# Two-pass graph network: edge messages summed per node, with node MLPs

A Trainium2 kernel in raw Bass, and a series of changes to it. Each change is traced through the code, then its result is given.

Edges are handled in G groups of eight 128-edge tiles, taken as four pairs, and the messages live in the 16 slots of `m_all`. For each pair the Pool queue gathers source rows by indirect DMA, raising `m_in[s]` by 16 per tile. The vector and scalar engines add the edge term and apply Relu in the first pass or Gelu in the second, and the tensor engine sums the rows by destination with a 0/1 selection matrix. The sums are copied out, turned and added into `acc`, while the node stages of each chunk are interleaved at steps fixed by tables such as `LAST_A` and `LAST_B`. Counting semaphores order the queues, and message slots, `zc_sb` buffers and PSUM banks are reused only behind them.

## The inputs

The reference program's inputs, by name, type and shape:

~~~text
x: float32 [6250, 256]
src: int32 [106250]
dst: int32 [106250]
edge_attr_256: float32 [106250, 256]
L0_gnn_W1: float32 [256, 256]
L0_gnn_b1: float32 [256]
L0_gnn_W2: float32 [256, 256]
L0_gnn_b2: float32 [256]
L0_gnn_bn1_gamma: float32 [256]
L0_gnn_bn1_beta: float32 [256]
L0_gnn_bn1_mean: float32 [256]
L0_gnn_bn1_var: float32 [256]
L0_gnn_bn2_gamma: float32 [256]
L0_gnn_bn2_beta: float32 [256]
L0_gnn_bn2_mean: float32 [256]
L0_gnn_bn2_var: float32 [256]
L1_gnn_W1m: float32 [256, 256]
L1_gnn_b1m: float32 [256]
L1_gnn_W2m: float32 [256, 256]
L1_gnn_b2m: float32 [256]
L1_gnn_W1u: float32 [256, 512]
L1_gnn_b1u: float32 [512]
L1_gnn_W2u: float32 [512, 256]
L1_gnn_b2u: float32 [256]
L1_gnn_gamma: float32 [256]
L1_gnn_beta: float32 [256]
~~~

## The kernel

This version passes the check below. Parts that the changes do not touch are left out, as marked.

~~~python
from collections import namedtuple
from contextlib import ExitStack
import numpy as np
import concourse.bass as bass
from concourse import mybir
ALU = mybir.AluOpType
ACT = mybir.ActivationFunctionType
AX_X = mybir.AxisListType.X
F32 = mybir.dt.float32
F32R = mybir.dt.float32r
I32 = mybir.dt.int32
P = 128
D = 256
KD = D // P
TILES = 8
PAIRS = TILES // 2
GROUP = TILES * P
WIN = 80
CHUNK = 242
BLK = 2
ROUND = 16
PER_ROUND = ROUND // PAIRS
ERING = 8
AHEAD = 3
ZBANKS = 4
EPS = 1e-5
OUTSIDE = -1.0e6
RSQRT_GUESS = 1597463007.0
VT = ["L0_b1", "L0_b2", "bn1_gamma", "bn1_beta", "bn1_mean", "bn1_var",
      "bn2_gamma", "bn2_beta", "bn2_mean", "bn2_var", "b2m", "b2u", "b1u_lo", "b1u_hi"]
VR = ["b1m", "gamma", "beta"]
A_AT, B_AT = 24, 30
STAGES_A = dict(xt=-10, xc=0, h=0, f=1, z1=2, d0=1, d1=2, d2=3, g=4, z2=5, t=7, u=8, uT=9, st=11, dev0=12, dev1=13,
                x1=14, x1T=15, xa=15, xb=16, x1Ts=17, xab=18, y0=18, y1=18, yr=20, y=22)
STAGES_B = dict(xa=0, xb=8, q=0, v0=3, g0=4, v1=7, g=8, w0=11, w1=12, r=13, dev0=16, dev1=17, t=20, s=21, ss=24,
                o=33, out=35)
DEV_A, DEV_B = 17, 17
ENDING = 80
NO = -10 ** 6
LAST_A = dict(
    xc=(None, None, -10, -3, -3), h=(None, None, -10, -2, 1), f=(None, None, -10, -2, 1), z1=(None, None, -9, -2, 1),
    d0=(None, None, -9, NO, NO), d1=(None, None, -8, NO, NO), d2=(None, None, -7, NO, NO),
    g=(None, None, -8, -1, 2), z2=(None, None, -7, -1, 3), t=(None, None, -5, 0, 4), u=(None, None, -5, 0, 4),
    uT=(None, None, -5, 0, 5), st=(None, -14, -4, 2, 6), dev0=(None, -13, -4, NO, NO), dev1=(None, -12, -3, NO, NO),
    x1=(None, -12, -3, 3, 8), x1T=(None, -11, -2, 2, 7), x1Ts=(None, -10, -1, 3, 6), y0=(None, -9, 0, 6, 8),
    y1=(None, -9, 4, NO, NO), yr=(None, -8, 7, 9, 11), xa=(None, -10, 12, 13, 14), xb=(None, -9, 12, 13, 14),
    degrees=(NO, NO, NO, 15, 16), xab=(None, -6, 12, 13, 14), y=(None, -4, 7, 9, 11))
LAST_B = dict(
    xa=(None, None, -11, 0, 0), xb=(None, None, -11, 0, 0), q=(None, None, -10, -2, 1), v0=(None, -15, -6, 1, 5),
    g0=(None, -16, -8, -1, 3), v1=(None, -12, -4, 4, 5), g=(None, -14, -6, 2, 4), w0=(None, -10, -2, 6, 7),
    w1=(None, -9, -1, NO, NO), r=(None, -11, -3, 2, 4), dev0=(None, -10, NO, NO, NO), dev1=(None, -9, NO, NO, NO),
    t=(None, -8, -1, 2, 4), s=(None, -7, 0, 3, 6), ss=(-12, -6, 0, 3, 6), nb=(NO, 0, 2, NO, NO),
    o=(-8, 1, 5, NO, NO), rows=(NO, NO, NO, 5, 7), out=(-4, 4, 6, 7, 8))
LAST_SUMS = 7
COPIES = (None, -16, -15, -11, -7, -3, 0)
TURNS = (-16, -12, -10, -7, -3, 1, 4)
ADDITIONS = (-16, -15, -13, -10, -6, -2, 1)
Tiles_a = namedtuple("Tiles_a", "xt h xc f g u x1 x1T y xa xb")
Tiles_b = namedtuple("Tiles_b", "q g2 r s o xa xb some")
Small = namedtuple("Small", "st mv ve rs nt nb")
def rounds(eng, body, first, stop, last):
    for i in range(first):
        for s in range(ROUND):
# ... lines 64 to 76 left out
def known(n):
    return isinstance(n, int)
def build(nc, x, xT, src, dst, edge, edgeT, w1T, w2T, w1m, w2mT, w1u, w2u, vt, vr, out):
    N = x.shape[0]
    E = edge.shape[0]
    full = E // GROUP
    G = -(-E // GROUP)
    M = G * PAIRS
    repeated = G * GROUP - E
    NW = -(-N // WIN)
    NPAD = N + WIN
    R = N // CHUNK
    ROUNDS = R + 1
    left = N - R * CHUNK
    C = R + 2
    H2 = w1u.shape[1]
    KH = H2 // P
    TURN = 512 - (KD + 1) * WIN
    assert M == ROUND * ROUNDS and G > full and KH == 2 * KD and G <= P and CHUNK % 2 == 0 and N % 4 == 2
    assert ENDING < left and left - ENDING <= P
    chunks = [(c * CHUNK, CHUNK) for c in range(R)] + [(R * CHUNK, left - ENDING), (N - ENDING, ENDING)]
    need = [PER_ROUND * (c + 1) + 1 for c in range(R)] + [G - 1, G]
    LOOP_A, LOOP_B = (3, ROUNDS - 1), (4, ROUNDS - 1)
    A_END, B_END = M + max(LAST_A["degrees"]), M + max(LAST_B["out"])
    LAST = C - 5
# ... lines 102 to 109 left out
    def due_a(stage, i, s):
        return due(stage, A_AT, STAGES_A, LAST_A, i, s)
    def due_b(stage, i, s):
        return due(stage, B_AT, STAGES_B, LAST_B, i, s)
    def last_group(places, i, s):
        found = [G - LAST_SUMS + e for e, n in enumerate(places) if known(i) and n is not None and M + n == i * ROUND + s]
        return divmod(found[0], PER_ROUND) if found else None
    def ending(c):
        return known(c) and c >= R
    def apart_b(c):
        return known(c) and c >= R - 1
    def rows_of(c):
        return (span(c)[1], 1) if ending(c) else (span(c)[1] // BLK, BLK)
    def span(c):
        return chunks[c] if known(c) else (c * CHUNK, CHUNK)
    def nodes(c):
        n0, w = span(c)
        return slice(n0, n0 + w) if known(c) else bass.ds(n0, w)
    def groups_needed(c):
        return need[c] if known(c) else PER_ROUND * c + PER_ROUND + 1
    def later(c):
        return not known(c) or 0 < c < R
    y_dram = nc.dram_tensor("y_scratch", [N, D], F32, kind="Internal").ap()
    xa_dram = nc.dram_tensor("xa_scratch", [N, D], F32, kind="Internal").ap()
    xb_dram = nc.dram_tensor("xb_scratch", [N, D], F32, kind="Internal").ap()
    z_dram = nc.dram_tensor("z_scratch", [G, P, AHEAD * D], F32, kind="Internal").ap()
    with ExitStack() as ctx:
        def sb(name, shape, dt=F32):
            return ctx.enter_context(nc.sbuf_tensor(name, shape, dt))
        def sem(name):
            return ctx.enter_context(nc.semaphore(name))
        def sems(name, n):
            return [sem(f"{name}{i}") for i in range(n)]
        bank = [ctx.enter_context(nc.psum_tensor(f"bank{i}", [P, 512], F32)) for i in range(8)]
# ... lines 144 to 150 left out
        with ExitStack() as first:
            def sb_first(name, shape):
                return first.enter_context(nc.sbuf_tensor(name, shape, F32))
# ... lines 154 to 193 left out
        def by_feature(i, of=KD):
            half = node[:, i:i + of // KD, 0:KD * CHUNK]
            return half.rearrange("p a (k n) -> p a k n", n=CHUNK)
        def by_node(i):
            return node[:, i, :].rearrange("p (b d) -> p b d", d=D)
        xt_n, h_n, xc_n, f_n, g_n, u_n = (by_feature(i)[:, 0] for i in range(6))
        x1_n, x1T_n, y_n, xa_n, xb_n = by_node(6), by_feature(7)[:, 0], by_node(8), by_node(9), by_node(10)
        q_n, g2_n, r_n, s_n, o_n = by_feature(0)[:, 0], by_feature(1, KH), by_node(3), by_node(4), by_node(5)
        xa_l, xb_l = by_node(9), by_node(10)
        nodes_a = Tiles_a(xt_n, h_n, xc_n, f_n, g_n, u_n, x1_n, x1T_n, y_n, xa_n, xb_n)
        nodes_b = Tiles_b(q_n, g2_n, r_n, s_n, o_n, xa_l, xb_l, some)
        last_b = Tiles_b(q_n, g2_n, r_n, by_node(6), by_node(6), by_node(7), by_node(8), some)
        def message_slot(e, i):
            return m_all[:, 6 * e + i, :, 0:chunks[R + e][1]]
        def message_rows(e, i, half):
            return m_all[:, 6 * e + i, half:half + 1, 0:D]
        def tiles_a(c):
            if not ending(c):
                return nodes_a
            e = c - R
            n0 = chunks[c][0] - R * CHUNK
            h, xc, f, u = (message_slot(e, i) for i in range(4))
            x1, xa, xb = (m_all[:, i, e:e + 1, 0:D] for i in (12, 13, 14))
            return Tiles_a(xt_x[:, :, n0:n0 + chunks[c][1]], h, xc, f, f, u, x1, xc, message_rows(e, 4, 1), xa, xb)
        def degree_rows(c):
            n0 = chunks[c][0] - R * CHUNK
            return m_all[:, 15, :, n0:n0 + chunks[c][1]]
        def tiles_b(c):
            if not ending(c):
                return last_b if apart_b(c) else nodes_b
            e = c - R
            n0 = chunks[c][0] - R * CHUNK
            g2 = m_all[:, 6 * e + 1:6 * e + 3, :, 0:chunks[c][1]]
            return Tiles_b(message_slot(e, 0), g2, message_rows(e, 3, 0), message_rows(e, 3, 1), message_rows(e, 4, 0),
                           message_rows(e, 4, 1), message_rows(e, 5, 0), some_x[:, n0:n0 + chunks[c][1]])
        def small(c):
            return small_x[c - R] if ending(c) else small_n
        flat = node[:].rearrange("p i n -> p (i n)")
        ends_f = [flat[0:G, i * GROUP:(i + 1) * GROUP] for i in range(2)]
        ends_i = [e.bitcast(I32) for e in ends_f]
# ... lines 234 to 238 left out
        def vec(name, k):
            return vt_sb[:, VT.index(name), k:k + 1]
        def row(name, rows, blocks):
            i = len(VR) if name == "b2u" else VR.index(name)
            return vr_sb[0:rows, i, :].unsqueeze(1).broadcast_to([rows, blocks, D])
# ... lines 244 to 252 left out
        ez_in, z_out = sems("ez_in", 2), sems("z_out", 2)
        z_ahead0, z_ahead, z_kept0, z_kept, z_put = map(sem, ("z_ahead0", "z_ahead", "z_kept0", "z_kept", "z_put"))
        e_moved = sem("e_moved")
        added, act_made, act_high, act_low, z_made = map(sem, ("added", "act_made", "act_high", "act_low", "z_made"))
        sel_made, pair_summed, sum_copied, sum_turned, acc_done = map(
            sem, ("sel_made", "pair_summed", "sum_copied", "sum_turned", "acc_done"))
        waited = sem("waited")
        gen_go, gen_added, gen_rel, gen_sel, gen_seg, gen_copied, gen_turned, gen_acc = map(
            sem, ("gen_go", "gen_added", "gen_rel", "gen_sel", "gen_seg", "gen_copied", "gen_turned", "gen_acc"))
        (xt_in, a_h, a_xc, a_f, a_z1, a_g, a_z2, a_t, a_u, a_uT, a_rs, a_x1, a_x1T, a_x1Ts, a_xab, a_y, a_yr, a_clear,
         a_dev, xab_out, y_out) = map(sem, (
            "xt_in", "a_h", "a_xc", "a_f", "a_z1", "a_g", "a_z2", "a_t", "a_u", "a_uT", "a_rs", "a_x1", "a_x1T",
            "a_x1Ts", "a_xab", "a_y", "a_yr", "a_clear", "a_dev", "xab_out", "y_out"))
        (xa_in, xb_in, b_q, b_v0, b_v, b_g0, b_g, b_w, b_r, b_s, b_nb, b_o, b_dev, o_out) = map(sem, (
            "xa_in", "xb_in", "b_q", "b_v0", "b_v", "b_g0", "b_g", "b_w", "b_r", "b_s", "b_nb", "b_o", "b_dev", "o_out"))
# ... lines 268 to 270 left out
        def dev_a(c):
            return (x_dev[c - R], 0) if ending(c) else (a_dev, DEV_A * c)
        def dev_b(c):
            return (x_dev[c - R], 4) if ending(c) else (b_dev, DEV_B * c)
        block = ctx.enter_context(nc.Block())
        def first_edge(g):
            return E - GROUP if g >= full else g * GROUP
        def edge_rows(n):
            g, j = divmod(n, PAIRS)
            rows = edge[first_edge(g):first_edge(g) + GROUP, :].rearrange("(p u) d -> p u d", u=TILES)
            return rows[:, 2 * j:2 * j + 2, :]
        def edge_columns(g, first, last):
            e0 = first_edge(g)
            return edgeT[:, e0 + first * P:e0 + last * P].rearrange("(k p) e -> p k e", p=P)
        def nodes_T(array, c):
            n0, w = chunks[c]
            return array.rearrange("(k p) n -> p k n", p=P)[:, :, n0:n0 + w]
        def node_rows(array, c):
            n0, w = chunks[c]
            return array[n0:n0 + w, :].rearrange("(b p) d -> p b d", b=rows_of(c)[1])
        def z_bank(s):
            return bank[4 + s % ZBANKS]
        def e_bank(s):
            return bank[4 + s % 2]
        ahead_bank = bank[6:8]
        def node_bank(c, i):
            return bank[(4 + 2 * (c - R) if ending(c) else 2) + i]
        def v_bank(c, half):
            return bank[4 + 2 * (c - R) + half if ending(c) else 3]
        def w_bank(c):
            return v_bank(c, 0)
        def e_used(i, s):
            return 16 * (2 * i + s // ERING + 1)
        def e_used_again(i, s):
            each = 32 if s % PAIRS == 2 else 16
            return each * (2 * i) + each * (s // ERING + 1) + 16 * (M // ERING)
        def m_used(i):
            return 32 * i + 32
        def m_used_again(i):
            return 32 * i + 32 + 32 * (M // ROUND)
        def ez_used(i, q):
            return 32 * i + 16 * (q // 2 + 1)
        @block.sync
        def _(sp):
            sp.dma_start(src_0[:], src[0:2 * GROUP].rearrange("(g p u) -> p g u", p=P, u=TILES)).then_inc(src_first, 16)
            sp.dma_start(vt_sb[:], vt).then_inc(vt_in, 16)
            for n in range(ERING):
# ... lines 318 to 320 left out
                if n in (1, 5):
                    g = n // PAIRS
                    sp.dma_start(ez_sb[g][:], edge_columns(g, TILES - AHEAD, TILES)).then_inc(ez_in[g], 16)
            for tile, array in ((w2mT_sb, w2mT), (w1u_sb, w1u), (w1T_sb, w1T), (w2T_sb, w2T)):
                sp.dma_start(tile[:], array.rearrange("(k p) m -> p k m", p=P)).then_inc(consts_in, 16)
# ... lines 326 to 328 left out
            def load_again(n):
# ... lines 330 to 333 left out
                if j == 2:
                    sp.wait_ge(z_out[g % 2], 16 * (g // 2 + 1))
                    sp.dma_start(e_all[:, slot, D:2 * D], z_dram[g, :, 0:D]).then_inc(e_in[slot], 16)
                if j == 3:
                    sp.dma_start(e_all[:, slot, :], z_dram[g, :, D:3 * D]).then_inc(e_in[slot], 16)
            def edges_first(n):
# ... lines 340 to 347 left out
                if j == 3 and 1 <= g <= G:
                    sp.wait_ge(z_kept0, g)
                    sp.wait_ge(z_kept, g)
                    sp.dma_start(z_dram[g - 1], zc_sb[(g - 1) % 2][:]).then_inc(z_out[(g - 1) % 2], 16)
            def edges_second(n):
                g, j = divmod(n, PAIRS)
# ... lines 354 to 359 left out
            def node_a(i, s):
                if (i, s) == (0, ROUND - 1):
                    sp.dma_start(xt_x, xT.rearrange("(k p) n -> p k n", p=P)[:, :, R * CHUNK:N]).then_inc(xt_x_in, 16)
                for c in due_a("xt", i, s):
                    if c:
# ... lines 365 to 369 left out
                for c in due_a("xab", i, s):
                    rows, t = rows_of(c)[0], tiles_a(c)
                    sp.wait_ge(a_xab, 2 * (c + 1))
                    sp.dma_start(node_rows(xa_dram, c), t.xa[0:rows, :, :]).then_inc(xab_out, 16)
                    sp.dma_start(node_rows(xb_dram, c), t.xb[0:rows, :, :]).then_inc(xab_out, 16)
                for c in due_a("y", i, s):
                    sp.wait_ge(a_yr, c + 1)
                    sp.dma_start(node_rows(y_dram, c), tiles_a(c).y[0:rows_of(c)[0], :, :]).then_inc(y_out, 16)
            def node_b(i, s):
                for c in due_b("xa", i, s):
# ... lines 380 to 387 left out
                    loaded = xa_x_in[c - R + 1] if apart_b(c) else xa_in
                    sp.dma_start(t.xa[0:rows, :, :], node_rows(xa_dram, c)).then_inc(loaded, 16)
                for c in due_b("xb", i, s):
                    rows, t = rows_of(c)[0], tiles_b(c)
                    if c and not apart_b(c):
                        sp.wait_ge(b_s, c)
                    loaded = xb_x_in[c - R + 1] if apart_b(c) else xb_in
                    sp.dma_start(t.xb[0:rows, :, :], node_rows(xb_dram, c)).then_inc(loaded, 16)
                for c in due_b("out", i, s):
                    if ending(c):
# ... lines 398 to 401 left out
            def prefill():
                sp.wait_ge(e_moved, M)
                for n in range(ERING):
                    load_again(n)
            def load_weights():
                sp.wait_ge(a_h, C)
                sp.wait_ge(a_xc, C)
                sp.dma_start(w2u_sb[:], w2u.rearrange("(k p) m -> p k m", p=P)).then_inc(w2u_in, 16)
# ... lines 410 to 429 left out
                for n in range(B_END + 1):
                    edges_second(n)
                    node_b(*divmod(n, ROUND))
            sp.wait_ge(o_out, 16 * C)
        @block.gpsimd
        def _(pool):
            def gather(table, sources, n):
                g, j = divmod(n, PAIRS)
                for t in range(2):
                    u = 2 * j + t
                    pool.indirect_dma_start(
                        out=m_sb[n % ROUND][:, t, :], out_offset=None, in_=table,
                        in_offset=bass.IndirectOffsetOnAxis(ap=sources(g, u), axis=0),
                    ).then_inc(m_in[n % ROUND], 16)
            pool.iota(iota_i[:], pattern=[[1, WIN]], base=0, channel_multiplier=0).then_inc(consts_made, 1)
            pool.iota(place[:], pattern=[[1, 1]], base=0, channel_multiplier=1).then_inc(consts_made, 1)
            pool.memset(ident[:], 0.0).then_inc(consts_made, 1)
            pool.memset(eps[:], EPS).then_inc(consts_made, 1)
            pool.memset(root[:], -0.5).then_inc(consts_made, 1)
            pool.wait_ge(consts_made, 5)
            pool.affine_select(out=ident[:], in_=ident[:], compare_op=ALU.not_equal, fill=1.0, base=0,
                               pattern=[[-1, P]], channel_multiplier=1).then_inc(consts_made, 1)
            pool.wait_ge(src_first, 16)
            for n in range(2 * PAIRS):
                gather(x, lambda g, u: src_0[:, g, u:u + 1], n)
            pool.wait_ge(lists_made, 2)
            for n in range(2 * PAIRS, M):
                if n >= ROUND:
                    pool.wait_ge(pair_summed, n - ROUND + 1)
                gather(x, lambda g, u: src_p[:, u, g:g + 1], n)
            def deviation(m, rows, at, n):
                pool.tensor_tensor(m.ve[0:rows, at], m.mv[0:rows, at, 1], eps[0:rows, at], ALU.add).then_inc(eps_added, 1)
                pool.wait_ge(eps_added, n)
                pool.tensor_tensor(m.rs[0:rows, at], m.ve[0:rows, at], root[0:rows, at], ALU.pow).then_inc(rooted, 1)
            def deviation_x(e, at, steps, n):
                pool.wait_ge(x_dev[e], steps)
                deviation(small_x[e], chunks[R + e][1], slice(at, at + 1), n)
            deviation_x(0, 0, 2, 1)
            deviation_x(1, 0, 2, 2)
            pool.wait_ge(lists_made, 4)
            pool.wait_ge(pair_summed, M)
            pool.wait_ge(y_out, 16 * C)
            for n in range(M):
                if n == 12:
                    pool.wait_ge(xab_out, 32 * C)
                    pool.wait_ge(a_clear, C)
                if n >= ROUND:
                    pool.wait_ge(added, M + n - ROUND + 1)
                gather(y_dram, lambda g, u: src_u[:, u, g:g + 1], n)
            rows = CHUNK // BLK
            pool.wait_ge(b_dev, DEV_B * (R - 1) + 2)
            pool.wait_ge(b_o, R - 2)
            deviation(small_n, rows, slice(0, 2 * BLK), 3)
            pool.wait_ge(b_dev, DEV_B * (R - 1) + 5)
            pool.wait_ge(b_o, R - 1)
            deviation(small_n, rows, slice(BLK, 2 * BLK), 4)
            deviation_x(0, 0, 6, 5)
            deviation_x(0, 1, 9, 6)
            deviation_x(1, 0, 6, 7)
            deviation_x(1, 1, 9, 8)
        @block.scalar
        def _(act):
# ... lines 492 to 507 left out
            def keep_weights():
                act.wait_ge(w_fused, 1)
                for k in range(KD):
                    act.copy(wmu_sb[:, k, :], bank[2 + k][:]).then_inc(w_kept, 1)
            def keep_bias():
                act.wait_ge(w_fused, 2)
                act.copy(bmu_hi[:], bank[2][0:1, :]).then_inc(w_kept, 1)
            def node_a(i, s):
# ... lines 516 to 540 left out
                        act.wait_ge(a_z2, c)
                    for k in range(KD):
                        last = act.activation(t.g[:, k, 0:w], node_bank(c, 0)[:, k * CHUNK:k * CHUNK + w], ACT.Gelu,
                                              bias=vec("L0_b1", k))
                    last.then_inc(a_g, 1)
                for c in due_a("x1", i, s):
                    if ending(c):
                        continue
                    (rows, blocks), t, m = rows_of(c), tiles_a(c), small(c)
                    act.wait_ge(a_rs, c + 1)
                    if later(c):
                        act.wait_ge(a_x1T, c)
                        act.wait_ge(a_xab, 2 * c)
                    for b in range(blocks):
# ... lines 555 to 565 left out
            def node_b(i, s):
                for half, (stage, made, done) in enumerate((("g0", b_v0, b_g0), ("g", b_v, b_g))):
                    for c in due_b(stage, i, s):
# ... lines 569 to 572 left out
                        for k in range(KD):
                            last = act.activation(t.g2[:, half, k, 0:w], v_bank(c, half)[:, k * CHUNK:k * CHUNK + w],
                                                  ACT.Gelu, bias=vec(("b1u_lo", "b1u_hi")[half], k))
                        last.then_inc(done, 1)
                for c in due_b("o", i, s):
                    (rows, blocks), t, m = rows_of(c), tiles_b(c), small(c)
# ... lines 579 to 586 left out
            def move_edges(i, s):
                act.wait_ge(e_in[s % ERING], e_used(i, s))
                if not (known(i) and ROUND * i + s < 2):
                    act.wait_ge(added, ROUND * i + s - 1)
                act.copy(e_bank(s)[:], e_all[:, s % ERING, :]).then_inc(e_moved, 1)
            def relu(i, s):
                act.wait_ge(added, ROUND * i + s + 1)
                act.activation(m_sb[s], m_sb[s], ACT.Relu).then_inc(act_made, 1)
            def keep_two(i, q):
                act.wait_ge(z_ahead0, PER_ROUND * i + q + 1)
                if not (known(i) and PER_ROUND * i + q < 2):
                    act.wait_ge(z_out[q % 2], 32 * i + 16 * (q // 2))
                act.copy(zc_sb[q % 2][:, 0:2 * D], ahead_bank[0][:]).then_inc(z_kept0, 1)
            def keep_third(i, q):
                act.wait_ge(z_ahead, PER_ROUND * i + q + 1)
                act.copy(zc_sb[q % 2][:, 2 * D:3 * D], ahead_bank[1][:, 0:D]).then_inc(z_kept, 1)
            def put_z(i, s, taken):
                act.wait_ge(e_in[s % ERING], e_used_again(i, s))
                if not (known(i) and ROUND * i + s < ZBANKS):
                    act.wait_ge(taken, ROUND * i + s - ZBANKS + 1)
                lo = D if s % PAIRS == 2 else 0
                if lo:
                    act.wait_ge(z_made, 3 * (PER_ROUND * i + s // PAIRS) + 3)
                act.copy(z_bank(s)[:, lo:2 * D], e_all[:, s % ERING, lo:2 * D]).then_inc(z_put, 1)
            def gelu(i, s):
                act.wait_ge(added, M + ROUND * i + s + 1)
                if not (known(i) and ROUND * i + s < ZBANKS):
                    act.wait_ge(pair_summed, M + ROUND * i + s - ZBANKS + 1)
                act.activation(m_hi[s % ZBANKS][:], z_bank(s)[:], ACT.Gelu).then_inc(act_high, 1)
                act.activation(z_bank(s)[:], z_bank(s)[:], ACT.Gelu).then_inc(act_made, 1)
            def copy_sums(first, i, q):
                h = PER_ROUND * i + q
                act.wait_ge(pair_summed, first + PAIRS * h + PAIRS)
                if not (known(h) and first == 0 and h < 2):
                    act.wait_ge(sum_turned, first // PAIRS + h - 1)
                act.copy(sum_n[q % 2][:], bank[q % 2][0:WIN, 0:D + 1]).then_inc(sum_copied, 1)
            def first_pass(i, s):
                if not known(i) or i * ROUND + s < M:
                    relu(i, s)
                after = (i, s + 2) if s + 2 < ROUND else (i + 1, s + 2 - ROUND)
                if not known(i) or ROUND * after[0] + after[1] < M:
                    move_edges(*after)
                q, j = divmod(s, PAIRS)
                if j == 3 and (not known(i) or PER_ROUND * i + q < G - 1):
                    keep_two(i, q)
                if known(i) and i * ROUND + s == M - 2:
                    act.wait_ge(z_out[q % 2], 32 * i + 16 * (q // 2))
                    keep_third(i, q)
                before = (i, q - 1) if q else (i - 1, PER_ROUND - 1)
                if j == 0 and (not known(i) or 0 <= PER_ROUND * before[0] + before[1] < G):
                    if not (known(i) and i * ROUND + s == M):
                        keep_third(*before)
                    copy_sums(0, *before)
                    if known(i) and i * ROUND + s == M:
                        keep_two(*before)
                if known(i) and i == 0:
                    if s == 8:
                        keep_weights()
                    if s == 11:
                        keep_bias()
                node_a(i, s)
# ... lines 648 to 667 left out
            def gelu_general(i, q):
                for j in range(2, PAIRS):
                    put_z(i, PAIRS * q + j, gen_added)
                for j in range(PAIRS):
                    s = PAIRS * q + j
                    act.wait_ge(gen_added, ROUND * i + s + 1)
                    act.activation(m_sb[s], m_sb[s], ACT.Gelu).then_inc(act_made, 1)
            with act.If(is_general > 0):
                keep_weights()
# ... lines 677 to 687 left out
        def _(pe):
            def turn_ends(i, by_place, to):
                rows = ends_f[i].rearrange("g (p u) -> g u p" if by_place else "g (u p) -> g u p", u=TILES)
                for u in range(TILES):
                    last = pe.transpose(bank[to + u // 4][:, u % 4 * G:(u % 4 + 1) * G], rows[:, u, :], ident[0:G, 0:G])
                last.then_inc(lists_turned, 1)
            pe.wait_ge(consts_made, 6)
            pe.wait_ge(ends_ready, 1)
            turn_ends(0, True, 0)
            pe.wait_ge(extent_ready, 1)
            pe.matmul(bank[4][:, 0:1], ones[:], extent[:, 2:3], start=True, stop=True).then_inc(counted, 1)
            pe.wait_ge(ends_ready, 2)
            turn_ends(1, True, 2)
# ... lines 701 to 817 left out
            def tile_sums(psum, selection, slot, u):
                return pe.matmul(psum[:, 0:D + 1], selection[:, u, :].bitcast(F32), m_all[:, slot, u % 2, 0:D + 1],
                                 start=(u == 0), stop=(u == TILES - 1), skip_group_check=True)
            def sum_all_windows(h, q):
                pe.sem_inc(gen_go, 1)
                with pe.Fori(0, NW) as k:
                    n = h * NW + k
                    pe.wait_ge(gen_sel, n + 1)
                    pe.wait_ge(gen_acc, n + 1)
                    for u in range(TILES):
                        last = tile_sums(bank[0], sel[0], PAIRS * q + u // 2, u)
                    last.then_inc(gen_seg, 1)
                    pe.wait_ge(gen_copied, n + 1)
                    turn_sums(bank[0], sum_n[0], True).then_inc(gen_turned, 1)
                pe.wait_ge(gen_seg, (h + 1) * NW)
                pe.sem_inc(pair_summed, PAIRS)
            def ahead(i, q, a):
# ... lines 835 to 844 left out
            def sums(i, s):
                q, j = divmod(s, PAIRS)
                g = PER_ROUND * i + q
                pe.wait_ge(act_made, ROUND * i + s + 1)
                if j == 0:
                    pe.wait_ge(sel_made, g + 1)
# ... lines 851 to 859 left out
                    pe.wait_ge(acc_done, h)
                turn_sums(bank[2 if first else q % 2], sum_n[q % 2], first == 0).then_inc(sum_turned, 1)
            def product(i, s, taken):
                pe.wait_ge(e_in[s % ERING], e_used_again(i, s))
                if not (known(i) and ROUND * i + s < ZBANKS):
                    pe.wait_ge(taken, ROUND * i + s - ZBANKS + 1)
                for t in range(2 if s % PAIRS < 2 else 1):
                    for k in range(KD):
                        last = pe.matmul(z_bank(s)[:, t * D:(t + 1) * D], eT_sb[s % ERING][:, k, t * P:(t + 1) * P],
                                         w1m_sb[:, k, :], start=(k == 0), stop=(k == KD - 1))
                last.then_inc(z_made, 1)
            def sums_split(i, s):
                q, j = divmod(s, PAIRS)
                h = G + PER_ROUND * i + q
                pe.wait_ge(act_low, ROUND * i + s + 1)
                if j == 0:
                    pe.wait_ge(sel_made, h + 1)
                    if known(h) and h < G + 2:
                        pe.wait_ge(acc_done, G)
                    else:
                        pe.wait_ge(sum_copied, h - 1)
                for t in range(2):
                    u = 2 * j + t
                    for part in (m_lo, m_hi):
                        last = pe.matmul(bank[q % 2][:, 0:D], sel[q % 2][:, u, :], part[s % ZBANKS][:, t * D:(t + 1) * D],
                                         start=(u == 0 and part is m_lo), stop=(u == TILES - 1 and part is m_hi),
                                         skip_group_check=True)
                last.then_inc(pair_summed, 1)
            def first_pass(i, s):
                q, j = divmod(s, PAIRS)
                if not known(i) or i * ROUND + s < M:
                    if known(i) and PER_ROUND * i + q == G - 1:
                        if j < 3:
                            ahead(i, q, (0, 2, 1)[j])
                    elif j != 1:
                        ahead(i, q, max(j - 1, 0))
                    sums(i, s)
                before = (i, q - 1) if q else (i - 1, PER_ROUND - 1)
                if j == 1 and (not known(i) or 0 <= PER_ROUND * before[0] + before[1] < G - 1):
                    turn_group(0, *before)
                if known(i) and i * ROUND + s == M:
                    turn_group(0, *before)
                if known(i) and i == 0:
                    if s == 6:
                        fuse_weights()
                    if s == 9:
                        fuse_bias()
                node_a(i, s)
# ... lines 908 to 920 left out
            def sums_general(i, q):
                for a in range(AHEAD):
                    ahead(i, q, a)
                pe.wait_ge(act_made, ROUND * i + PAIRS * (q + 1))
                sum_all_windows(PER_ROUND * i + q, q)
            def products_general(i, q):
                for j in range(3):
                    product(i, PAIRS * q + j, gen_added)
                pe.wait_ge(act_made, M + ROUND * i + PAIRS * (q + 1))
                sum_all_windows(G + PER_ROUND * i + q, q)
            def banks_left():
# ... lines 932 to 950 left out
        def _(dve):
            steps = [0]
            def link(instruction):
                steps[0] += 1
                instruction.then_inc(tiny, 1)
                dve.wait_ge(tiny, steps[0])
            def chain(instruction, of, value):
                instruction.then_inc(of, 1)
                dve.wait_ge(of, value)
            def apart():
                dve.sem_inc(waited, 1)
            def rsqrt_guess(y, v, t, variance):
                yield dve.tensor_scalar(v, variance, EPS, None, ALU.add)
                yield dve.tensor_scalar(t.bitcast(I32), v.bitcast(I32), 1, None, ALU.logical_shift_right)
                yield dve.tensor_scalar(y.bitcast(I32), t.bitcast(I32), -1.0, RSQRT_GUESS, ALU.mult, ALU.add)
            def newton(y, v, t):
                yield dve.tensor_tensor(t, y, y, ALU.mult)
                yield dve.scalar_tensor_tensor(out=t, in0=t, scalar=-0.5, in1=v, op0=ALU.mult, op1=ALU.mult)
                yield dve.scalar_tensor_tensor(out=y, in0=t, scalar=1.5, in1=y, op0=ALU.add, op1=ALU.mult)
# ... lines 970 to 992 left out
            link(dve.tensor_tensor(bn_t[:, 0, :], bn_s[:, 0, :], v["bn1_mean"], ALU.mult))
            link(dve.tensor_tensor(bn_c[:, 0, :], v["bn1_beta"], bn_t[:, 0, :], ALU.subtract))
            link(dve.tensor_tensor(bn_t[:, 1, :], v["L0_b2"], v["bn2_mean"], ALU.subtract))
            link(dve.tensor_tensor(bn_t[:, 1, :], bn_t[:, 1, :], bn_s[:, 1, :], ALU.mult))
            dve.tensor_tensor(bn_c[:, 1, :], bn_t[:, 1, :], v["bn2_beta"], ALU.add).then_inc(bn_made, 1)
            dve.wait_ge(bn_made, 1)
            dve.wait_ge(consts_made, 6)
            dve.tensor_copy(iota[:], iota_i[:])
            link(dve.tensor_scalar(repeat[:], place[:], float(full), OUTSIDE, ALU.is_equal, ALU.mult))
            dve.wait_ge(ends_in[0], 48)
            link(dve.tensor_copy(ends_f[0], ends_i[0]))
            link(dve.tensor_copy(win_col[0:G, :], ends_f[0][:, 0:1]))
            link(dve.tensor_scalar(ends_f[0], ends_f[0], win_col[0:G, :], None, ALU.subtract))
# ... lines 1006 to 1022 left out
            dve.wait_ge(counted, 1)
            dve.tensor_scalar(general[:], bank[4][:, 0:1], 1.0, None, ALU.min).then_inc(general_made, 1)
            for i, (to, at) in enumerate(((rel_p, 0), (src_p, 2), (rel_u, 6), (src_u, 0))):
                dve.wait_ge(lists_turned, i + 1)
# ... lines 1027 to 1033 left out
            def keep_rest():
                dve.wait_ge(w_kept, KD + 1)
                dve.tensor_tensor(bmu_lo[:], bank[2][0:1, :], bmu_hi[:].bitcast(F32), ALU.subtract).then_inc(w_kept, 1)
                dve.tensor_copy(vr_sb[:, len(VR), :], bank[3][:, 0:D]).then_inc(w_kept, 1)
            def select(s, positions):
                return dve.tensor_tensor(sel[s][:, :, 0:WIN], iota[:].unsqueeze(1).broadcast_to([P, TILES, WIN]),
                                         positions.broadcast_to([P, TILES, WIN]), ALU.is_equal)
            def selection(rel, first, i, q):
# ... lines 1042 to 1045 left out
                select(q % 2, rel[:, :, g:g + 1] if known(g) else rel[:, :, bass.ds(g, 1)]).then_inc(sel_made, 1)
            def accumulate(psum, w, rows, done):
                at_w = acc[:, 0:rows, bass.ds(w, WIN)]
                dve.tensor_tensor(at_w, at_w, psum[:, TURN:TURN + rows * WIN].rearrange("p (k n) -> p k n", n=WIN),
                                  ALU.add).then_inc(done, 1)
            def accumulate_group(first, i, q, rows):
                h = first + PER_ROUND * i + q
# ... lines 1053 to 1058 left out
            def all_windows(rel, first, i, q, rows):
# ... lines 1060 to 1063 left out
                dve.tensor_tensor(rel_k[:], rel[:, :, bass.ds(g, 1)].rearrange("p u a -> p (u a)"),
                                  win_bc[:, bass.ds(g, 1)].broadcast_to([P, TILES]), ALU.add).then_inc(gen_rel, 1)
                with dve.Fori(0, NW) as k:
                    n = h * NW + k
                    dve.wait_ge(gen_rel, h * (NW + 1) + k + 1)
                    select(0, rel_k[:].unsqueeze(2)).then_inc(gen_sel, 1)
                    dve.wait_ge(gen_sel, n + 1)
                    dve.tensor_scalar(rel_k[:], rel_k[:], float(-WIN), None, ALU.add).then_inc(gen_rel, 1)
                    dve.wait_ge(gen_seg, n + 1)
                    dve.tensor_copy(sum_n[0][:], bank[0][0:WIN, 0:D + 1]).then_inc(gen_copied, 1)
                    dve.wait_ge(gen_turned, n + 1)
                    accumulate(bank[0], k * WIN, rows, gen_acc)
                dve.wait_ge(gen_acc, (h + 1) * NW + 1)
                dve.sem_inc(acc_done, 1)
            def add_edges(i, s):
                dve.wait_ge(e_moved, ROUND * i + s + 1)
                dve.wait_ge(m_in[s], m_used(i))
                dve.tensor_tensor(m_sb[s], e_bank(s)[:].rearrange("p (t d) -> p t d", d=D), m_sb[s], ALU.add
                                  ).then_inc(added, 1)
            def add_rows(i, s, in_place, done):
                q, j = divmod(s, PAIRS)
                g = PER_ROUND * i + q
                if j < 3:
                    dve.wait_ge(z_made, 3 * g + j + 1)
                if j >= 2:
                    dve.wait_ge(z_put, 2 * g + j - 1)
                dve.wait_ge(m_in[s], m_used_again(i))
                z = z_bank(s)[:].rearrange("p (t d) -> p t d", d=D)
                dve.tensor_tensor(z if in_place else m_sb[s], z, m_sb[s], ALU.add).then_inc(done, 1)
            def low_part(i, s):
                dve.wait_ge(act_high, ROUND * i + s + 1)
                dve.wait_ge(act_made, M + ROUND * i + s + 1)
                dve.tensor_tensor(m_lo[s % ZBANKS][:], z_bank(s)[:], m_hi[s % ZBANKS][:].bitcast(F32), ALU.subtract
                                  ).then_inc(act_low, 1)
            def statistics(m, values, rows, blocks, at=0):
                for b in range(blocks):
                    last = dve.bn_stats(m.st[0:rows, b, :], values(b))
                yield last
                apart()
                for b in range(blocks):
                    last = dve.bn_aggr(m.mv[0:rows, at + b, :], m.st[0:rows, b, :])
                yield last
# ... lines 1106 to 1113 left out
            def negative_mean(m, rows, at):
                return dve.scalar_tensor_tensor(out=m.nb[0:rows, :], in0=m.mv[0:rows, at, 0], scalar=-1.0,
                                                in1=m.rs[0:rows, at], op0=ALU.mult, op1=ALU.mult)
# ... lines 1117 to 1121 left out
            def node_a(i, s):
                for c in due_a("h", i, s):
# ... lines 1124 to 1132 left out
                    dve.scalar_tensor_tensor(out=t.h[:, :, 0:w], in0=t.xt[:, :, 0:w], scalar=2.0,
                                             in1=acc[:, 0:KD, nodes(c)], op0=ALU.mult, op1=ALU.add).then_inc(a_h, 1)
                for c in due_a("d0", i, s):
                    w, u, (dev, n) = span(c)[1], tiles_a(c).u, dev_a(c)
# ... lines 1137 to 1145 left out
                for c in due_a("t", i, s):
# ... lines 1147 to 1149 left out
                    dve.tensor_tensor(h[:, :, 0:w],
                                      node_bank(c, 0)[:, 0:KD * CHUNK].rearrange("p (k n) -> p k n", n=CHUNK)[:, :, 0:w],
                                      h[:, :, 0:w], ALU.add).then_inc(a_t, 1)
                for c in due_a("u", i, s):
                    w, t = span(c)[1], tiles_a(c)
# ... lines 1155 to 1177 left out
                for c in due_a("x1", i, s):
                    if ending(c):
# ... lines 1180 to 1182 left out
                        dve.tensor_scalar(tiles_a(c).x1[0:rows, 0, :], node_bank(c, 1)[0:rows, 0:D], m.mv[0:rows, 0, 0:1],
                                          m.rs[0:rows, 0:1], ALU.subtract, ALU.mult).then_inc(x_x1, 1)
                for c in due_a("yr", i, s):
                    rows, blocks = rows_of(c)
# ... lines 1187 to 1287 left out
            def first_pass_general(i, q):
                for j in range(PAIRS):
                    add_edges(i, PAIRS * q + j)
                all_windows(rel_p, 0, i, q, KD + 1)
# ... lines 1292 to 1296 left out
            def first_pass(i, s):
                q, j = divmod(s, PAIRS)
                if not known(i) or i * ROUND + s < M:
                    add_edges(i, s)
                before = (i, q - 1) if q else (i - 1, PER_ROUND - 1)
                if j == 3 and (not known(i) or 0 <= PER_ROUND * before[0] + before[1] < G - PER_ROUND):
                    accumulate_group(0, *before, KD + 1)
                if known(i) and G - PER_ROUND <= PER_ROUND * before[0] + before[1] < G:
                    if j == (1 if PER_ROUND * before[0] + before[1] == G - 1 else 2):
                        accumulate_group(0, *before, KD + 1)
                after = (i, q + 1) if q + 1 < PER_ROUND else (i + 1, 0)
                if j == 2 and (not known(i) or PER_ROUND * after[0] + after[1] < G):
                    selection(rel_p, 0, *after)
                if known(i) and i == 0 and s == 13:
                    keep_rest()
                node_a(i, s)
# ... lines 1313 to 1348 left out
def kernel(**inputs):
# ... lines 1350 to 1365 left out
    args = {k: nc.dram_tensor(f"in_{k}", v.shape, mybir.dt.from_np(v.dtype), kind="ExternalInput").ap()
            for k, v in arrays.items()}
    out = nc.dram_tensor("out", list(a["x"].shape), F32, kind="ExternalOutput").ap()
# ... lines 1369 to 1372 left out
~~~

## The check

Each version is built for the chip and then run in the instruction-level simulator with its race detector on. The run must end, and the outputs must be finite and agree with the reference within bounds. A version can fail by a data race (a PSUM bank conflict among them), a semaphore race, a deadlock, NaN or inf, wrong values, a read of memory that it has not written, or a refusal by the build. The simulator fills memory that was never written with NaN and refuses most reads of bytes that still belong to an earlier tile.

## Change 1, to the kernel above

This one passes the check and is taken as given; a later change starts from it.

~~~diff
--- before.py
+++ after.py
@@ -46,15 +46,15 @@
     y1=(None, -9, 4, NO, NO), yr=(None, -8, 7, 9, 11), xa=(None, -10, 12, 13, 14), xb=(None, -9, 12, 13, 14),
     degrees=(NO, NO, NO, 15, 16), xab=(None, -6, 12, 13, 14), y=(None, -4, 7, 9, 11))
 LAST_B = dict(
-    xa=(None, None, -11, 0, 0), xb=(None, None, -11, 0, 0), q=(None, None, -10, -2, 1), v0=(None, -15, -6, 1, 5),
-    g0=(None, -16, -8, -1, 3), v1=(None, -12, -4, 4, 5), g=(None, -14, -6, 2, 4), w0=(None, -10, -2, 6, 7),
-    w1=(None, -9, -1, NO, NO), r=(None, -11, -3, 2, 4), dev0=(None, -10, NO, NO, NO), dev1=(None, -9, NO, NO, NO),
-    t=(None, -8, -1, 2, 4), s=(None, -7, 0, 3, 6), ss=(-12, -6, 0, 3, 6), nb=(NO, 0, 2, NO, NO),
-    o=(-8, 1, 5, NO, NO), rows=(NO, NO, NO, 5, 7), out=(-4, 4, 6, 7, 8))
+    xa=(None, None, -9, 7, 1), xb=(None, -9, -16, -3, 1), q=(None, None, -9, -2, 0), v0=(None, -16, -6, 0, 7),
+    g0=(None, -16, -7, 0, 4), v1=(None, -13, -4, 4, 11), g=(None, -14, -6, 0, 8), w0=(None, -12, -1, 5, 11),
+    w1=(None, -11, -1, NO, NO), r=(None, -11, -2, 1, 5), dev0=(None, -7, NO, NO, NO), dev1=(None, -6, NO, NO, NO),
+    t=(-16, -6, 0, 1, 5), s=(-14, -5, 0, 3, 6), ss=(-12, -4, 0, 3, 8), nb=(NO, -1, 1, NO, NO), o=(-7, 0, 0, NO, NO),
+    rows=(NO, NO, NO, 14, 18), out=(-8, -3, 8, 13, 19))
 LAST_SUMS = 7
-COPIES = (None, -16, -15, -11, -7, -3, 0)
-TURNS = (-16, -12, -10, -7, -3, 1, 4)
-ADDITIONS = (-16, -15, -13, -10, -6, -2, 1)
+COPIES = (None, -16, -14, -11, -6, -4, -1)
+TURNS = (-16, -14, -12, -8, -3, 0, 5)
+ADDITIONS = (-16, -14, -12, -9, -3, -2, 0)
 Tiles_a = namedtuple("Tiles_a", "xt h xc f g u x1 x1T y xa xb")
 Tiles_b = namedtuple("Tiles_b", "q g2 r s o xa xb some")
 Small = namedtuple("Small", "st mv ve rs nt nb")
@@ -92,7 +92,7 @@
     H2 = w1u.shape[1]
     KH = H2 // P
     TURN = 512 - (KD + 1) * WIN
-    assert M == ROUND * ROUNDS and G > full and KH == 2 * KD and G <= P and CHUNK % 2 == 0 and N % 4 == 2
+    assert P <= repeated < 2 * P and M == ROUND * ROUNDS and G > full and KH == 2 * KD and G <= P and CHUNK % 2 == 0 and N % 4 == 2
     assert ENDING < left and left - ENDING <= P
     chunks = [(c * CHUNK, CHUNK) for c in range(R)] + [(R * CHUNK, left - ENDING), (N - ENDING, ENDING)]
     need = [PER_ROUND * (c + 1) + 1 for c in range(R)] + [G - 1, G]
@@ -308,6 +308,8 @@
             return 32 * i + 32
         def m_used_again(i):
             return 32 * i + 32 + 32 * (M // ROUND)
+        def tile_of(i, s):
+            return 1 if known(i) and ROUND * i + s == M - PAIRS else 0
         def ez_used(i, q):
             return 32 * i + 16 * (q // 2 + 1)
         @block.sync
@@ -433,9 +435,9 @@
             sp.wait_ge(o_out, 16 * C)
         @block.gpsimd
         def _(pool):
-            def gather(table, sources, n):
+            def gather(table, sources, n, first=0):
                 g, j = divmod(n, PAIRS)
-                for t in range(2):
+                for t in range(first, 2):
                     u = 2 * j + t
                     pool.indirect_dma_start(
                         out=m_sb[n % ROUND][:, t, :], out_offset=None, in_=table,
@@ -475,7 +477,7 @@
                     pool.wait_ge(a_clear, C)
                 if n >= ROUND:
                     pool.wait_ge(added, M + n - ROUND + 1)
-                gather(y_dram, lambda g, u: src_u[:, u, g:g + 1], n)
+                gather(y_dram, lambda g, u: src_u[:, u, g:g + 1], n, tile_of(*divmod(n, ROUND)))
             rows = CHUNK // BLK
             pool.wait_ge(b_dev, DEV_B * (R - 1) + 2)
             pool.wait_ge(b_o, R - 2)
@@ -612,8 +614,9 @@
                 act.wait_ge(added, M + ROUND * i + s + 1)
                 if not (known(i) and ROUND * i + s < ZBANKS):
                     act.wait_ge(pair_summed, M + ROUND * i + s - ZBANKS + 1)
-                act.activation(m_hi[s % ZBANKS][:], z_bank(s)[:], ACT.Gelu).then_inc(act_high, 1)
-                act.activation(z_bank(s)[:], z_bank(s)[:], ACT.Gelu).then_inc(act_made, 1)
+                z, hi = (a[:, tile_of(i, s) * D:2 * D] for a in (z_bank(s), m_hi[s % ZBANKS]))
+                act.activation(hi, z, ACT.Gelu).then_inc(act_high, 1)
+                act.activation(z, z, ACT.Gelu).then_inc(act_made, 1)
             def copy_sums(first, i, q):
                 h = PER_ROUND * i + q
                 act.wait_ge(pair_summed, first + PAIRS * h + PAIRS)
@@ -878,11 +881,11 @@
                         pe.wait_ge(acc_done, G)
                     else:
                         pe.wait_ge(sum_copied, h - 1)
-                for t in range(2):
+                for t in range(tile_of(i, s), 2):
                     u = 2 * j + t
                     for part in (m_lo, m_hi):
                         last = pe.matmul(bank[q % 2][:, 0:D], sel[q % 2][:, u, :], part[s % ZBANKS][:, t * D:(t + 1) * D],
-                                         start=(u == 0 and part is m_lo), stop=(u == TILES - 1 and part is m_hi),
+                                         start=(u == 2 * j + tile_of(i, s) and j == 0 and part is m_lo), stop=(u == TILES - 1 and part is m_hi),
                                          skip_group_check=True)
                 last.then_inc(pair_summed, 1)
             def first_pass(i, s):
@@ -1087,14 +1090,14 @@
                     dve.wait_ge(z_made, 3 * g + j + 1)
                 if j >= 2:
                     dve.wait_ge(z_put, 2 * g + j - 1)
-                dve.wait_ge(m_in[s], m_used_again(i))
-                z = z_bank(s)[:].rearrange("p (t d) -> p t d", d=D)
-                dve.tensor_tensor(z if in_place else m_sb[s], z, m_sb[s], ALU.add).then_inc(done, 1)
+                dve.wait_ge(m_in[s], m_used_again(i) - 16 * tile_of(i, s))
+                z, m = z_bank(s)[:].rearrange("p (t d) -> p t d", d=D)[:, tile_of(i, s):2, :], m_sb[s][:, tile_of(i, s):2, :]
+                dve.tensor_tensor(z if in_place else m, z, m, ALU.add).then_inc(done, 1)
             def low_part(i, s):
                 dve.wait_ge(act_high, ROUND * i + s + 1)
                 dve.wait_ge(act_made, M + ROUND * i + s + 1)
-                dve.tensor_tensor(m_lo[s % ZBANKS][:], z_bank(s)[:], m_hi[s % ZBANKS][:].bitcast(F32), ALU.subtract
-                                  ).then_inc(act_low, 1)
+                lo, z, hi = (a[:, tile_of(i, s) * D:2 * D] for a in (m_lo[s % ZBANKS], z_bank(s), m_hi[s % ZBANKS]))
+                dve.tensor_tensor(lo, z, hi.bitcast(F32), ALU.subtract).then_inc(act_low, 1)
             def statistics(m, values, rows, blocks, at=0):
                 for b in range(blocks):
                     last = dve.bn_stats(m.st[0:rows, b, :], values(b))
~~~

## Change 2, to the kernel above

~~~diff
--- before.py
+++ after.py
@@ -630,7 +630,6 @@
                 if j == 3 and (not known(i) or PER_ROUND * i + q < G - 1):
                     keep_two(i, q)
                 if known(i) and i * ROUND + s == M - 2:
-                    act.wait_ge(z_out[q % 2], 32 * i + 16 * (q // 2))
                     keep_third(i, q)
                 before = (i, q - 1) if q else (i - 1, PER_ROUND - 1)
                 if j == 0 and (not known(i) or 0 <= PER_ROUND * before[0] + before[1] < G):
~~~

The change removes the scalar queue's wait on `z_out[q % 2]` that precedes `keep_third` at step `M - 2`. Two things are to be checked: whether the earlier `z_dram` store out of `zc_sb[q % 2]` is ordered before `keep_third` writes columns `2 * D:3 * D`, and whether `keep_two` for the last group still waits for that store before writing the other columns.

Step `M - 2` has i = `ROUNDS - 1` and s = 14, so q = 3, the group is G - 1 and the buffer is `zc_sb[1]`. That buffer last held group G - 3. The sync queue's `sp.dma_start(z_dram[g - 1], zc_sb[(g - 1) % 2][:])` reads all of it, columns `2 * D:3 * D` included, and each odd group's store raises `z_out[1]` by 16. Through group G - 3 there are 2 * i + 1 such stores, so their count is 32 * i + 16, the value the removed line asked for.

What remains in `keep_third` is a wait on `z_ahead`, not on the store's semaphore. The scalar queue's previous wait on `z_out[1]` is in `keep_two` for group G - 3, where q = 1 gives 32 * i. That reaches only the store of group G - 5, so the copy can overwrite bytes that the store of G - 3 is still reading.

`keep_two(*before)` for group G - 1 runs at step `M` and does wait for 32 * i + 16, so columns `0:2 * D` are ordered. For other groups `keep_two` precedes `keep_third`; here it follows by two steps and cannot protect it. The write races with the store.

Verdict: it fails with a data race.

Result: the version failed with a data race.

~~~text
RaceCondition: Single-core race (core 0)
WRITE(zc1) without proper synchronization with prior op READ(zc1) that updates z_out1 to 816, but this WRITE only waited on z_out1 >= 800. The prior op is SDMA packets on HWDGE queue of SP (qSPDynamicHW) engines 0,1,2,3,4,5,6,7,8,9,10,11,12,13,14,15 (#727 on engine 0).
Prior Instruction I-4440 :  SP DMACopy wait:S[z_kept]>=102 out=[dt.float32@z_scratch_set+9928704:[[768, 128], [1, 768]]] in=[dt.float32@zc1_set:[[768, 128], [1, 768]]] queue=qSPDynamicHW mode=Copy oob_is_err=True cce_op=AluOpType.bypass single_packet=False ant_dge_precooked=True  update:S[z_out1]+=16
Current Instruction I-13047 : ACT TensorCopy wait:S[z_ahead]>=104 out=[dt.float32@zc1_set+512:[[768, 128], [1, 256]]] in=[dt.float32@bank7_set:[[512, 128], [1, 256]]]  update:S[z_kept]++1
Prior Instruction Traceback:
  File
~~~

## Change 3, on top of change 1

This one passes the check and is taken as given; a later change starts from it.

~~~diff
--- before.py
+++ after.py
@@ -866,7 +866,7 @@
                 pe.wait_ge(e_in[s % ERING], e_used_again(i, s))
                 if not (known(i) and ROUND * i + s < ZBANKS):
                     pe.wait_ge(taken, ROUND * i + s - ZBANKS + 1)
-                for t in range(2 if s % PAIRS < 2 else 1):
+                for t in range(tile_of(i, s), 2 if s % PAIRS < 2 else 1):
                     for k in range(KD):
                         last = pe.matmul(z_bank(s)[:, t * D:(t + 1) * D], eT_sb[s % ERING][:, k, t * P:(t + 1) * P],
                                          w1m_sb[:, k, :], start=(k == 0), stop=(k == KD - 1))
@@ -885,7 +885,7 @@
                     u = 2 * j + t
                     for part in (m_lo, m_hi):
                         last = pe.matmul(bank[q % 2][:, 0:D], sel[q % 2][:, u, :], part[s % ZBANKS][:, t * D:(t + 1) * D],
-                                         start=(u == 2 * j + tile_of(i, s) and j == 0 and part is m_lo), stop=(u == TILES - 1 and part is m_hi),
+                                         start=(u == 0 and part is m_lo), stop=(u == TILES - 1 and part is m_hi),
                                          skip_group_check=True)
                 last.then_inc(pair_summed, 1)
             def first_pass(i, s):
~~~

## Change 4, to the kernel above

~~~diff
--- before.py
+++ after.py
@@ -544,8 +544,6 @@
                                               bias=vec("L0_b1", k))
                     last.then_inc(a_g, 1)
                 for c in due_a("x1", i, s):
-                    if ending(c):
-                        continue
                     (rows, blocks), t, m = rows_of(c), tiles_a(c), small(c)
                     act.wait_ge(a_rs, c + 1)
                     if later(c):
@@ -630,7 +628,6 @@
                 if j == 3 and (not known(i) or PER_ROUND * i + q < G - 1):
                     keep_two(i, q)
                 if known(i) and i * ROUND + s == M - 2:
-                    act.wait_ge(z_out[q % 2], 32 * i + 16 * (q // 2))
                     keep_third(i, q)
                 before = (i, q - 1) if q else (i - 1, PER_ROUND - 1)
                 if j == 0 and (not known(i) or 0 <= PER_ROUND * before[0] + before[1] < G):
@@ -691,7 +688,7 @@
                 for u in range(TILES):
                     last = pe.transpose(bank[to + u // 4][:, u % 4 * G:(u % 4 + 1) * G], rows[:, u, :], ident[0:G, 0:G])
                 last.then_inc(lists_turned, 1)
-            pe.wait_ge(consts_made, 6)
+            pe.wait_ge(consts_made, 4)
             pe.wait_ge(ends_ready, 1)
             turn_ends(0, True, 0)
             pe.wait_ge(extent_ready, 1)
@@ -996,7 +993,7 @@
             link(dve.tensor_tensor(bn_t[:, 1, :], bn_t[:, 1, :], bn_s[:, 1, :], ALU.mult))
             dve.tensor_tensor(bn_c[:, 1, :], bn_t[:, 1, :], v["bn2_beta"], ALU.add).then_inc(bn_made, 1)
             dve.wait_ge(bn_made, 1)
-            dve.wait_ge(consts_made, 6)
+            dve.wait_ge(consts_made, 4)
             dve.tensor_copy(iota[:], iota_i[:])
             link(dve.tensor_scalar(repeat[:], place[:], float(full), OUTSIDE, ALU.is_equal, ALU.mult))
             dve.wait_ge(ends_in[0], 48)
~~~

The change lets the scalar `x1` stage run for ending chunks, drops the `z_out` wait before the last `keep_third`, and lowers two `consts_made` waits from 6 to 4. Two things are to be checked: whether `ident` is complete when `turn_ends` first reads it, and whether an ending chunk's `x1` has one writer whose `a_rs` wait can be met.

Pool raises `consts_made` once each for `iota_i`, `place`, the memset of `ident`, `eps` and `root`. It then waits for 5, and `pool.affine_select(out=ident[:], ...)` raises the sixth. A count of 4 means that `ident` has been zeroed and `eps` set; the select that writes the ones has not been issued. The tensor queue now waits for 4 and then for `ends_ready`, and `turn_ends(0, True, 0)` reads `ident[0:G, 0:G]`. The vector queue's own wait is lowered to 4 as well, so no printed wait orders the select before this read. On the chip the transposes could multiply by zeros.

For an ending chunk the vector engine already writes `tiles_a(c).x1` and raises `x_x1`. Without the `continue` the scalar `x1` stage, whose writing lines are not printed, would be a second writer. It waits for `a_rs`, while the printed maker of an ending chunk's `rs`, Pool's `deviation`, raises `rooted`.

The dropped `z_out` wait is another fault: `keep_third` at step `M - 2` no longer waits for the store of group G - 3 out of `zc_sb[1]`. Both lie near the end of the first pass, whereas `turn_ends` runs in the setup, so the data race on `ident` is met first.

Verdict: it fails with a data race.

Result: the version failed with a data race.

~~~text
RaceCondition: Single-core race (core 0)
READ(ident) without proper synchronization with prior op WRITE(ident) which is Pool instruction #11, but this READ is only synchronized with Pool instructions through #9.
Prior Instruction I-5770 :  PL TensorScalarAffineSelect out=[dt.float32@ident_set:[[128, 128], [1, 128]]] in=[R[Pool_val_1065353216_5771], dt.float32@ident_set:[[128, 128], [1, 128]]] base=0 pattern=[[-1, 128]] channel_multiplier=1 compare_op=AluOpType.not_equal fill_value=nan  update:S[consts_made]++1
Current Instruction I-13915 :  PE Matmult wait:S[ends_ready]>=1 out=[dt.float32@bank0_set:[[512, 128], [1, 104]]] in=[dt.float32@ident_set:[[128, 104], [1, 104]], dt.float32@node_set:[[5632, 104], [8, 128]]] start_tensor_calc=True stop_tensor_calc=True is_transpose=True tile_size=(128, 128) tile_position=(0, 0) 
~~~

## Change 5, on top of change 3

~~~diff
--- before.py
+++ after.py
@@ -46,15 +46,15 @@
     y1=(None, -9, 4, NO, NO), yr=(None, -8, 7, 9, 11), xa=(None, -10, 12, 13, 14), xb=(None, -9, 12, 13, 14),
     degrees=(NO, NO, NO, 15, 16), xab=(None, -6, 12, 13, 14), y=(None, -4, 7, 9, 11))
 LAST_B = dict(
-    xa=(None, None, -9, 7, 1), xb=(None, -9, -16, -3, 1), q=(None, None, -9, -2, 0), v0=(None, -16, -6, 0, 7),
-    g0=(None, -16, -7, 0, 4), v1=(None, -13, -4, 4, 11), g=(None, -14, -6, 0, 8), w0=(None, -12, -1, 5, 11),
-    w1=(None, -11, -1, NO, NO), r=(None, -11, -2, 1, 5), dev0=(None, -7, NO, NO, NO), dev1=(None, -6, NO, NO, NO),
-    t=(-16, -6, 0, 1, 5), s=(-14, -5, 0, 3, 6), ss=(-12, -4, 0, 3, 8), nb=(NO, -1, 1, NO, NO), o=(-7, 0, 0, NO, NO),
-    rows=(NO, NO, NO, 14, 18), out=(-8, -3, 8, 13, 19))
+    xa=(None, None, -11, 0, 0), xb=(None, None, -11, 0, 0), q=(None, None, -10, -2, 1), v0=(None, -15, -6, 1, 5),
+    g0=(None, -16, -8, -1, 3), v1=(None, -12, -4, 4, 5), g=(None, -14, -6, 2, 4), w0=(None, -10, -2, 6, 7),
+    w1=(None, -9, -1, NO, NO), r=(None, -11, -3, 2, 4), dev0=(None, -10, NO, NO, NO), dev1=(None, -9, NO, NO, NO),
+    t=(None, -8, -1, 2, 4), s=(None, -7, 0, 3, 6), ss=(-12, -6, 0, 3, 6), nb=(NO, 0, 2, NO, NO),
+    o=(-8, 1, 5, NO, NO), rows=(NO, NO, NO, 5, 7), out=(-4, 4, 6, 7, 8))
 LAST_SUMS = 7
-COPIES = (None, -16, -14, -11, -6, -4, -1)
-TURNS = (-16, -14, -12, -8, -3, 0, 5)
-ADDITIONS = (-16, -14, -12, -9, -3, -2, 0)
+COPIES = (None, -16, -15, -11, -7, -3, 0)
+TURNS = (-16, -12, -10, -7, -3, 1, 4)
+ADDITIONS = (-16, -15, -13, -10, -6, -2, 1)
 Tiles_a = namedtuple("Tiles_a", "xt h xc f g u x1 x1T y xa xb")
 Tiles_b = namedtuple("Tiles_b", "q g2 r s o xa xb some")
 Small = namedtuple("Small", "st mv ve rs nt nb")
@@ -885,7 +885,7 @@
                     u = 2 * j + t
                     for part in (m_lo, m_hi):
                         last = pe.matmul(bank[q % 2][:, 0:D], sel[q % 2][:, u, :], part[s % ZBANKS][:, t * D:(t + 1) * D],
-                                         start=(u == 0 and part is m_lo), stop=(u == TILES - 1 and part is m_hi),
+                                         start=(u == 2 * j + tile_of(i, s) and j == 0 and part is m_lo), stop=(u == TILES - 1 and part is m_hi),
                                          skip_group_check=True)
                 last.then_inc(pair_summed, 1)
             def first_pass(i, s):
~~~

The change restores the earlier `LAST_B`, `COPIES`, `TURNS` and `ADDITIONS`, and sets `start` in `sums_split` by `u == 2 * j + tile_of(i, s) and j == 0`, with tile 0 still skipped. Two things are to be checked: whether each group's first matmul into `bank[q % 2]`, and no other, carries `start=True`, and whether no stage reads the half of `z_bank(s)` that `product` skips.

In `sums_split` an ordinary pair has `tile_of(i, s)` = 0, so `start` is true only for j = 0, u = 0 and `m_lo`. Pair `M - PAIRS` is s = 12, with q = 3 and j = 0; its loop begins at t = 1, and u = 1 equals `2 * j + tile_of(i, s)`. Its `m_lo` matmul is the last group's first into `bank[1]` and carries `start=True`; `j == 0` keeps every later pair from doing so. By the Trainium skill's page "PSUM — Partial Sum Buffer", that one clear makes it overwrite and the rest accumulate.

For this pair `product` writes only columns `D:2 * D` of `z_bank(12)`. `add_rows` slices `tile_of(i, s):2`, `gelu` and `low_part` slice `tile_of(i, s) * D:2 * D`, and `sums_split` reads the parts at t = 1. `put_z` serves pairs 2 and 3 only. None of them reads the skipped half.

`gather` issues only tile 1, so `m_in[12]` ends at 64 * ROUNDS - 16, exactly what `add_rows` awaits. Since `repeated >= P`, tile 0 holds only edges already in group G - 2. The restored tables are those of the kernel above, and apart from `gather` each printed stage of this pair raises its semaphores as before.

Verdict: it passes the check.

Result: the version passed the check.

## Change 6, to the kernel above

~~~diff
--- before.py
+++ after.py
@@ -204,7 +204,7 @@
         nodes_b = Tiles_b(q_n, g2_n, r_n, s_n, o_n, xa_l, xb_l, some)
         last_b = Tiles_b(q_n, g2_n, r_n, by_node(6), by_node(6), by_node(7), by_node(8), some)
         def message_slot(e, i):
-            return m_all[:, 6 * e + i, :, 0:chunks[R + e][1]]
+            return m_all[:, i, :, 0:chunks[R + e][1]]
         def message_rows(e, i, half):
             return m_all[:, 6 * e + i, half:half + 1, 0:D]
         def tiles_a(c):
@@ -212,9 +212,9 @@
                 return nodes_a
             e = c - R
             n0 = chunks[c][0] - R * CHUNK
-            h, xc, f, u = (message_slot(e, i) for i in range(4))
+            h, xc, f, u = (message_slot(e, i) for i in ((0, 1, 2, 3), (6, 5, 7, 8))[e])
             x1, xa, xb = (m_all[:, i, e:e + 1, 0:D] for i in (12, 13, 14))
-            return Tiles_a(xt_x[:, :, n0:n0 + chunks[c][1]], h, xc, f, f, u, x1, xc, message_rows(e, 4, 1), xa, xb)
+            return Tiles_a(xt_x[:, :, n0:n0 + chunks[c][1]], h, xc, f, f, u, x1, xc, m_all[:, (4, 9)[e], 1:2, 0:D], xa, xb)
         def degree_rows(c):
             n0 = chunks[c][0] - R * CHUNK
             return m_all[:, 15, :, n0:n0 + chunks[c][1]]
@@ -224,7 +224,7 @@
             e = c - R
             n0 = chunks[c][0] - R * CHUNK
             g2 = m_all[:, 6 * e + 1:6 * e + 3, :, 0:chunks[c][1]]
-            return Tiles_b(message_slot(e, 0), g2, message_rows(e, 3, 0), message_rows(e, 3, 1), message_rows(e, 4, 0),
+            return Tiles_b(message_slot(e, 6 * e), g2, message_rows(e, 3, 0), message_rows(e, 3, 1), message_rows(e, 4, 0),
                            message_rows(e, 4, 1), message_rows(e, 5, 0), some_x[:, n0:n0 + chunks[c][1]])
         def small(c):
             return small_x[c - R] if ending(c) else small_n
@@ -256,9 +256,10 @@
         added, act_made, act_high, act_low, z_made = map(sem, ("added", "act_made", "act_high", "act_low", "z_made"))
         sel_made, pair_summed, sum_copied, sum_turned, acc_done = map(
             sem, ("sel_made", "pair_summed", "sum_copied", "sum_turned", "acc_done"))
+        lo_made = sem("lo_made")
         waited = sem("waited")
-        gen_go, gen_added, gen_rel, gen_sel, gen_seg, gen_copied, gen_turned, gen_acc = map(
-            sem, ("gen_go", "gen_added", "gen_rel", "gen_sel", "gen_seg", "gen_copied", "gen_turned", "gen_acc"))
+        gen_go, gen_first, gen_added, gen_rel, gen_sel, gen_seg, gen_copied, gen_turned, gen_acc = map(
+            sem, ("gen_go", "gen_first", "gen_added", "gen_rel", "gen_sel", "gen_seg", "gen_copied", "gen_turned", "gen_acc"))
         (xt_in, a_h, a_xc, a_f, a_z1, a_g, a_z2, a_t, a_u, a_uT, a_rs, a_x1, a_x1T, a_x1Ts, a_xab, a_y, a_yr, a_clear,
          a_dev, xab_out, y_out) = map(sem, (
             "xt_in", "a_h", "a_xc", "a_f", "a_z1", "a_g", "a_z2", "a_t", "a_u", "a_uT", "a_rs", "a_x1", "a_x1T",
~~~

The change moves the second ending chunk's `xc`, `f`, `u` and `y` to other `m_all` slots, makes `message_slot` take absolute indices, and declares semaphores `lo_made` and `gen_first`. Two things are to be checked: whether slots 5, 7, 8 and 9 are free from their new first write until their last read, and whether `tiles_b` still names the slots it named before.

For the second ending chunk, e = 1, `xc` moves from slot 7 to 5, `f` from 8 to 7, `u` from 9 to 8 and `y` from 10 to 9, while `h` stays in 6. In the node stages of the first pass the first ending chunk holds slots 0 to 4, `x1`, `xa` and `xb` hold 12 to 14 and `degree_rows` holds 15, so no other chunk's tile lies in slots 5, 7, 8 and 9 there. Slot s last carries the message of pair M - 16 + s in the first pass. Every moved tile goes to a lower slot, and the Trainium skill's page "TensorE: Matmul & The Clock Gate" says matmuls complete in program order. A wait that covered the old slot's message therefore covers the new one's.

At the other end, Pool refills slots 0 to 11 only after `pool.wait_ge(y_out, 16 * C)`, when all C chunks' `y` stores are done. Old and new slots stand behind this same wait.

In `tiles_b`, `message_slot(e, 6 * e)` with absolute indexing names slot 0 or 6, as `message_slot(e, 0)` did. `g2` and the `message_rows` calls keep their `6 * e` offsets. No printed line raises or awaits `lo_made` or `gen_first`, so they gate nothing.

Verdict: it passes the check.

Result: the version passed the check.
